# A change to a kernel

A Trainium2 kernel in raw Bass. Each change is traced through the code before it is run; then its result is given, and at the end why.

## The inputs

From the reference program:

~~~python
kernel_name = 'mk_gnn_preln_d2_gnn_r32_72d554'
~~~

The reference program's inputs, by name, type and shape:

~~~text
x: float32 [3125, 256]
src: int32 [53125]
dst: int32 [53125]
edge_attr_64: float32 [53125, 64]
L0_gnn_W1: float32 [64, 256]
L0_gnn_b1: float32 [256]
L0_gnn_W2: float32 [256, 256]
L0_gnn_b2: float32 [256]
L0_gnn_U1: float32 [512, 256]
L0_gnn_c1: float32 [256]
L0_gnn_U2: float32 [256, 256]
L0_gnn_c2: float32 [256]
L1_gnn_W_in: float32 [256, 256]
L1_gnn_b_in: float32 [256]
L1_gnn_W_out: float32 [256, 256]
L1_gnn_b_out: float32 [256]
~~~

## The kernel

This version passes the check below. Parts that the changes do not touch are left out, as marked.

~~~python
import concourse.bass as bass
from concourse import mybir
from contextlib import ExitStack
FP32 = mybir.dt.float32
FP16 = mybir.dt.float16
BF16 = mybir.dt.bfloat16
I32 = mybir.dt.int32
U32 = mybir.dt.uint32
ALU = mybir.AluOpType
ACT = mybir.ActivationFunctionType
AX = mybir.AxisListType
N_NODES = 3125
N_EDGES = 53125
D = 256
R = 64
P = 125
NT = N_NODES // P
EC = N_EDGES // P
NSTEPS = 6
EPS = 1e-5
WIN = 128
GW = 2
GRP = WIN * GW
NG = (N_EDGES + NT * (GRP - 1)) // GRP
NG += NG % 2
TG = 2
TURNS = NG // TG
NW = TG * GW
# ... lines 29 to 32 left out
HALF = D // 2
MSG_SCALE = 1024.0
COLS = 256
LOW = 2048.0
class Link:
    def __init__(self, eng, sem):
        self.eng, self.sem, self.n = eng, sem, 0
# ... lines 40 to 43 left out
def prepare(nc, t, x, src, dst, h_dram):
    with ExitStack() as ctx:
        sb = lambda n, s, d: ctx.enter_context(nc.sbuf_tensor(n, s, d))
        sem = lambda n: ctx.enter_context(nc.semaphore(n))
        xs = sb("xs", [P, NT, D], FP32)
        hs = sb("hs", [P, NT, D], FP32)
        stats = sb("stats", [P, NT, 6], FP32)
        mv = sb("mv", [P, NT, 2], FP32)
        rstd = sb("rstd", [P, NT], FP32)
        nmr = sb("nmr", [P, NT], FP32)
        here = sb("here", [CHK, (N_EDGES - 1) // CHK], I32)
        after = sb("after", [CHK, (N_EDGES - 1) // CHK], I32)
# ... lines 56 to 62 left out
        ps = ctx.enter_context(nc.psum_tensor("ps_sort", [128, 512], FP32))
        made, chain, var_ready, std_ready, norm_ready, h_ready, h_out = (
            sem(n) for n in ("made", "prep_chain", "var_ready", "std_ready", "norm_ready", "h_ready", "h_out"))
# ... lines 66 to 83 left out
        def _(pool):
# ... lines 85 to 92 left out
            pool.affine_select(out=t.ident[:, :], in_=t.ident[:, :], compare_op=ALU.not_equal, fill=1.0,
                               base=0, pattern=[[-1, 128]], channel_multiplier=1).then_inc(made, 1)
            pool.affine_select(out=t.before[:, :], in_=t.before[:, :], compare_op=ALU.is_gt, fill=0.0,
                               base=0, pattern=[[1, 128]], channel_multiplier=-1).then_inc(made, 1)
# ... lines 97 to 101 left out
        def _(pe):
# ... lines 103 to 108 left out
        def _(act):
# ... lines 110 to 112 left out
            for n in range(NT):
                last = nc.scalar.activation(hs[:, n, :], xs[:, n, :], ACT.Relu, bias=nmr[:, n:n + 1],
                                            scale=rstd[:, n:n + 1])
# ... lines 116 to 118 left out
        def _(dve):
# ... lines 120 to 186 left out
def edge_sort(nc, t, src, attr, in_order):
    with ExitStack() as ctx:
        sb = lambda n, s, d: ctx.enter_context(nc.sbuf_tensor(n, s, d))
        sem = lambda n: ctx.enter_context(nc.semaphore(n))
# ... lines 191 to 200 left out
        ids_in, chain, filled, passed = (sem("s_" + n) for n in ("ids_in", "chain", "filled", "passed"))
# ... lines 202 to 208 left out
        def _(sp):
# ... lines 210 to 222 left out
        def _(pool):
            pool.memset(t.gate_cell[:, :], 0.0).then_inc(passed, 1)
            def scatter(q, turn):
# ... lines 226 to 228 left out
                for s in range(SLOT):
                    at = slot_pos[:, q, s:s + 1].bitcast(U32)
                    for to, what in zip(in_order, (slot_src[:, q, s:s + 1], slot_dst[:, q, s:s + 1], attrs[:, q, s, :])):
                        to = to if len(to.shape) == 2 else to.rearrange("(n o) -> n o", o=1)
# ... lines 233 to 242 left out
        def _(dve):
            v = nc.vector
            def fill(c, q, turn, landed):
# ... lines 246 to 250 left out
                v.tensor_copy(slot_pos[:, q, :], pos_i[:, bass.ds(c * SLOT, SLOT)]).then_inc(filled, 1)
            with dve.If(dve.value_load(t.unsorted[0:1, 0:1], min_val=0, max_val=N_EDGES) > 0):
# ... lines 253 to 256 left out
                with dve.Fori(0, NT) as b:
                    v.tensor_scalar(hot[:, :], t.bucket[:, :], t.cols[0:P, bass.ds(b, 1)], None, ALU.is_equal).then_inc(chain, 1)
                    dve.wait_ge(chain, b * 4 + (n2 + 1))
                    v.tensor_tensor_scan(rank[:, :], hot[:, :], zeros[:, :], t.base[:, bass.ds(b, 1)], ALU.add, ALU.add).then_inc(chain, 1)
                    dve.wait_ge(chain, b * 4 + (n2 + 2))
                    v.tensor_tensor(hot[:, :], hot[:, :], rank[:, :], ALU.mult).then_inc(chain, 1)
                    dve.wait_ge(chain, b * 4 + (n2 + 3))
                    v.tensor_tensor(pos[:, :], pos[:, :], hot[:, :], ALU.add).then_inc(chain, 1)
                    dve.wait_ge(chain, b * 4 + (n2 + 4))
                link.n = n2 + 4 * NT
                link(v.tensor_copy(pos_i[:, :], pos[:, :]))
                dve.wait_ge(ids_in, 16)
                fill(0, 0, None, 16)
                fill(1, 1, None, 16)
                with dve.Fori(1, HALVES) as k:
                    fill(2 * k, 0, k, 16 * k + 16)
                    fill(2 * k + 1, 1, k, 16 * k + 16)
                fill(NCH - 1, 0, HALVES, 16 * HALVES + 16)
                dve.wait_ge(chain, link.n + 2 * NCH)
class Turn:
    def __init__(self, k, c):
        self.n, self.half, self.slot = 2 * k + c, k + c // 2, c % 2
def need(eng, sem, value):
    if not isinstance(value, int) or value > 0:
# ... lines 281 to 294 stand in the diff
    v = nc.vector
    hi, rest = work[:, 0, :], work[:, 1, :]
    acc = work[:, 2, :]
    link(v.tensor_copy(parts[:, :], row[:, :]))
    link(v.tensor_copy(hi, parts[:, :]))
    link(v.tensor_scalar(acc, hi, t.ident[0:3, 0:1], None, ALU.mult))
    link(v.tensor_tensor(rest, row[:, :], hi, ALU.subtract))
    link(v.tensor_copy(parts[:, :], rest))
    link(v.tensor_copy(hi, parts[:, :]))
    link(v.scalar_tensor_tensor(out=acc, in0=hi, scalar=t.ident[0:3, 1:2], in1=acc, op0=ALU.mult, op1=ALU.add))
    link(v.tensor_tensor(rest, rest, hi, ALU.subtract))
    link(v.scalar_tensor_tensor(out=acc, in0=rest, scalar=t.ident[0:3, 2:3], in1=acc, op0=ALU.mult, op1=ALU.add))
    link(v.tensor_copy(parts[:, :], acc))
def edge_messages(nc, t, h_dram, src, dst, attr, in_order, W1, b1, W2, b2):
    with ExitStack() as ctx:
        sb = lambda n, s, d: ctx.enter_context(nc.sbuf_tensor(n, s, d))
        pb = lambda n, s: ctx.enter_context(nc.psum_tensor(n, s, FP32))
        sem = lambda n: ctx.enter_context(nc.semaphore(n))
# ... lines 313 to 318 left out
        at = sb("attr_tile", [128, 2, NW, R], FP32)
# ... lines 320 to 324 left out
        sg = sb("sg", [128, 2, 2, 2 * WIN], FP32)
        hid = sb("hid", [128, 2, 2, 2 * WIN], FP32)
        gate = sb("gate", [128, NW, D], FP32)
# ... lines 328 to 331 left out
        psT = pb("psT", [128, 512])
# ... lines 333 to 342 left out
        DEPTH = 4
# ... lines 344 to 346 left out
        def _(sp):
# ... lines 348 to 354 left out
            def loads(src, dst, attr):
                def step(back):
                    g = back(0)
                    if g is None:
                        return
                    need(sp, turned, g.n - 1)
                    need(sp, ids_ready, g.n - 1)
                    for u in range(TG):
                        row = sp.value_load(t.group_row[0:1, bass.ds(g.n * TG + u, 1)], min_val=0, max_val=N_EDGES - GRP)
                        rows = bass.ds(row, GRP)
                        pairs = lambda a: a[rows].rearrange("(p j) -> p j", j=GW)
                        sp.dma_start(ids[:, g.slot, 0, u, :], pairs(src)).then_inc(rec_in[g.slot], 16)
                        sp.dma_start(ids[:, g.slot, 1, u, :], pairs(dst)).then_inc(rec_in[g.slot], 16)
                        sp.dma_start(at[:, g.slot, u * GW:(u + 1) * GW, :],
                                     attr[rows, :].rearrange("(p j) c -> p j c", j=GW)).then_inc(rec_in[g.slot], 16)
# ... lines 370 to 375 left out
        def _(pool):
            pool.memset(t.gate_cell[:, :], 0.0).then_inc(passed, 1)
            def step(back):
                g = back(0)
                if g is None:
                    return
                need(pool, msg_ready, g.n - 1)
                pool.wait_ge(ids_ready, g.n + 1)
                pool.wait_ge(passed, g.n + 1)
                pool.tensor_tensor(t.gate_cell[:, 1:2], t.gate_cell[:, 0:1], t.gate_cell[:, 0:1], ALU.add).then_inc(passed, 1)
                for j in range(NW):
                    pool.indirect_dma_start(
                        out=hg[:, g.slot, j, :], out_offset=None, in_=h_dram[:, :],
                        in_offset=bass.IndirectOffsetOnAxis(ap=src_i[:, g.slot, j:j + 1].bitcast(U32), axis=0)
                    ).then_inc(hg_in[g.slot], 16)
            pipeline(pool, TURNS, DEPTH, step)
        @block.tensor
        def _(pe):
# ... lines 394 to 437 left out
        def _(act):
# ... lines 439 to 464 left out
        def _(dve):
# ... lines 466 to 473 left out
            def step(back):
# ... lines 475 to 513 left out
                if g is not None:
                    for u in range(TG):
# ... lines 516 to 520 left out
                        v.tensor_tensor(at_b, at_b, psA[0:P, u:u + 1, 0:D + 1], ALU.add).then_inc(sum_added, 1)
            pipeline(dve, TURNS, DEPTH, step)
            dve.wait_ge(sum_added, TG * TURNS)
def node_update(nc, t, x, h_dram, x1_dram, U1, c1, U2, c2):
    with ExitStack() as ctx:
        sb = lambda n, s, d: ctx.enter_context(nc.sbuf_tensor(n, s, d))
        pb = lambda n, s: ctx.enter_context(nc.psum_tensor(n, s, FP32))
        sem = lambda n: ctx.enter_context(nc.semaphore(n))
# ... lines 529 to 534 left out
        cat = sb("cat", [P, 2, 2, D], FP32)
        h = sb("h_all", [P, NT, D], FP32)
        catT = sb("catT", [128, 2, 4, P], FP32)
        sg = sb("sgu", [128, 2, P], FP32)
        hid = sb("hidu", [128, 2, P], FP32)
        psT = pb("psT1", [128, 4, P])
# ... lines 541 to 549 stand in the diff
        block = ctx.enter_context(nc.Block())
        @block.sync
        def _(sp):
            sp.dma_start(u1[:, :, :], U1.rearrange("(m p) n -> p m n", p=128)).then_inc(w_in, 16)
            sp.dma_start(u2[:, :, :], U2.rearrange("(m p) n -> p m n", p=128)).then_inc(w_in, 16)
            sp.dma_start(c1c[:, :], c1.rearrange("(m p) -> p m", p=128), allow_slow_non_contiguous=True).then_inc(w_in, 16)
            for r in range(3):
                sp.dma_start(c2r[r:r + 1, :], c2.rearrange("(o n) -> o n", o=1)).then_inc(w_in, 16)
            sp.dma_start(h[:, :, :], h_dram.rearrange("(n p) d -> p n d", p=P)).then_inc(xh_in, 16)
            sp.dma_start(t.x1[:, :, :], x.rearrange("(n p) d -> p n d", p=P)).then_inc(xh_in, 16)
            sp.wait_ge(x1_ready, NT)
            sp.dma_start(x1_dram.rearrange("(n p) d -> p n d", p=P), t.x1[:, :, :]).then_inc(stored, 16)
            sp.wait_ge(stored, 16)
        @block.gpsimd
        def _(pool):
            pool.wait_ge(xh_in, 32)
            def step(back):
                g = back(0)
                if g is not None:
                    need(pool, turned, g.n - 1)
                    pool.tensor_copy(cat[:, g.slot, 0, :], h[:, bass.ds(g.n, 1), :].rearrange("p o d -> p (o d)")).then_inc(sums_set, 1)
                    pool.tensor_copy(cat[:, g.slot, 1, :], t.sums[:, bass.ds(g.n, 1), 0:D].rearrange("p o d -> p (o d)")).then_inc(sums_set, 1)
            pipeline(pool, NT, DEPTH, step)
        @block.tensor
        def _(pe):
# ... lines 575 to 603 left out
        def _(act):
            act.wait_ge(w_in, 6 * 16)
            def step(back):
                g = back(0)
                if g is not None:
                    act.wait_ge(turned, g.n + 1)
                    need(act, up_done, g.n - 1)
                    nc.scalar.copy(catT[:, g.slot, 0:2, :], psT[:, 0:2, :])
                    nc.scalar.mul(catT[:, g.slot, 2:4, :], psT[:, 2:4, :], 1.0 / MSG_SCALE).then_inc(copied, 1)
                g = back(1)
                if g is not None:
                    act.wait_ge(up_done, g.n + 1)
                    need(act, hid_ready, g.n)
                    for m in range(2):
                        last = nc.scalar.activation(sg[:, m, :], psU[:, m, :], ACT.Sigmoid, bias=c1c[:, m:m + 1])
                    last.then_inc(sig_ready, 1)
            pipeline(act, NT, DEPTH, step)
        @block.vector
        def _(dve):
            link = Link(dve, chain)
            v = nc.vector
            dve.wait_ge(w_in, 6 * 16)
            split_row(nc, link, t, c2p, c2r, c2w)
            dve.sem_inc(b_split, 1)
            dve.wait_ge(xh_in, 32)
            v.tensor_tensor(t.x1[:, :, :], t.x1[:, :, :], h[:, :, :], ALU.add).then_inc(base_ready, 1)
            dve.wait_ge(base_ready, 1)
            def step(back):
                g = back(1)
                if g is not None:
                    dve.wait_ge(sig_ready, g.n + 1)
                    need(dve, down_done, g.n)
                    for m in range(2):
                        last = v.scalar_tensor_tensor(out=hid[:, m, :], in0=psU[:, m, :], scalar=c1c[:, m:m + 1],
                                                      in1=sg[:, m, :], op0=ALU.add, op1=ALU.mult)
                    last.then_inc(hid_ready, 1)
                g = back(2)
                if g is not None:
# ... lines 642 to 650 stand in the diff
        pb = lambda n, s: ctx.enter_context(nc.psum_tensor(n, s, FP32))
        sem = lambda n: ctx.enter_context(nc.semaphore(n))
        wi = sb("wi", [128, 2, D], FP32)
# ... lines 654 to 673 stand in the diff
        @block.sync
        def _(sp):
            sp.dma_start(wi[:, :, :], Win.rearrange("(m p) n -> p m n", p=128)).then_inc(w_in, 16)
            for r in range(3):
                sp.dma_start(bir[r:r + 1, :], bin_.rearrange("(o n) -> o n", o=1)).then_inc(w_in, 16)
            sp.wait_ge(scaled, 1)
            sp.dma_start(y_dram.rearrange("(n p) d -> p n d", p=P), y[:, :, :]).then_inc(stored, 16)
            sp.wait_ge(stored, 16)
        @block.gpsimd
        def _(pool):
            pool.memset(big[:, :], 0.0).then_inc(max_all, 1)
            pool.wait_ge(max_ready, 1)
            pool.partition_all_reduce(big[:, 1:2], big[:, 0:1], 128, bass.bass_isa.ReduceOp.max).then_inc(max_all, 1)
# ... lines 687 to 710 stand in the diff
            nc.scalar.activation(rstd[:, :], nmr[:, :], ACT.Sqrt).then_inc(std_ready, 1)
            act.wait_ge(norm_ready, 1)
# ... lines 713 to 736 stand in the diff
            dve.wait_ge(std_ready, 1)
            v.scalar_tensor_tensor(out=nmr[:, :], in0=mv[:, :, 0], scalar=-1.0, in1=rstd[:, :],
                                   op0=ALU.mult, op1=ALU.mult).then_inc(norm_ready, 1)
            dve.wait_ge(w_in, 4 * 16)
            split_row(nc, link, t, bip, bir, biw)
            dve.sem_inc(b_split, 1)
# ... lines 743 to 758 stand in the diff
            dve.wait_ge(max_all, 2)
            bits = lambda c: big[:, c:c + 1].bitcast(I32)
            link(v.tensor_scalar(bits(2), bits(1), 0x7F800000, None, ALU.bitwise_and))
            link(v.tensor_scalar(t.scale[:, 0:1].bitcast(I32), bits(2), -1.0, float((254 + 13) << 23), ALU.mult, ALU.add))
            link(v.tensor_scalar(t.scale[:, 1:2].bitcast(I32), bits(2), float(13 << 23), None, ALU.subtract))
            v.tensor_scalar(y[:, :, :], y[:, :, :], t.scale[0:P, 0:1], None, ALU.mult).then_inc(scaled, 1)
PIECE = 500
NPIECE = -(-N_NODES // PIECE)
def count_edges(nc, t):
    with ExitStack() as ctx:
        sb = lambda n, s, d: ctx.enter_context(nc.sbuf_tensor(n, s, d))
        sem = lambda n: ctx.enter_context(nc.semaphore(n))
# ... lines 771 to 778 left out
        ps = [ctx.enter_context(nc.psum_tensor(f"ps_count{i}", [128, 512], FP32)) for i in range(NPIECE)]
        chain, part_ready, key_ready, window_done, block_done, taken = (
            sem("c_" + n) for n in ("chain", "part_ready", "key_ready", "window_done", "block_done", "taken"))
# ... lines 782 to 786 left out
        def _(pool):
# ... lines 788 to 791 left out
        def _(pe):
# ... lines 793 to 805 left out
            def step(back):
                g = back(0)
                if g is None:
                    return
                for j in range(GW):
                    pe.wait_ge(key_ready, g.n * GW + j + 1)
                    if j == 0:
                        pe.wait_ge(part_ready, g.n + 1)
                        opens = pe.value_load(t.opens[0:1, bass.ds(g.n, 1)], min_val=0, max_val=1)
                        with pe.If(opens > 0):
                            multiply(g, j, True)
                        with pe.Else():
                            multiply(g, j, False)
                    else:
                        multiply(g, j, False)
# ... lines 821 to 832 left out
        def _(act):
            def step(back):
                g = back(0)
                if g is not None:
                    take(act, g, range(BY_ACT), taken, nc.scalar.copy)
# ... lines 838 to 840 left out
        def _(dve):
# ... lines 842 to 856 left out
            def step(back):
                g, before = back(0), back(1)
                if g is not None:
                    need(dve, block_done, (g.n - 1) * NPIECE)
                    for j in range(GW):
                        last = v.tensor_scalar(hot_part[:, g.slot, j, :], t.cols[:, 0:128], part[:, bass.ds(g.n * GW + j, 1)],
                                               None, ALU.is_equal)
                    last.then_inc(part_ready, 1)
                    for j in range(GW):
                        v.tensor_scalar(hot_key[:, g.slot, j, :], cols_h[:, :], key[:, bass.ds(g.n * GW + j, 1)],
                                        None, ALU.is_equal).then_inc(key_ready, 1)
                if before is not None:
                    take(dve, before, range(BY_ACT, NPIECE), taken_v, v.tensor_copy)
            pipeline(dve, NG, 1, step)
            dve.wait_ge(taken_v, NG * (NPIECE - BY_ACT))
def degrees(nc, t):
    with ExitStack() as ctx:
        inv = ctx.enter_context(nc.sbuf_tensor("inv", [P, NT], FP32))
        chain = ctx.enter_context(nc.semaphore("d_chain"))
        block = ctx.enter_context(nc.Block())
        @block.vector
        def _(dve):
            link = Link(dve, chain)
            v = nc.vector
            link(v.tensor_scalar(inv[:, :], t.sums[:, :, D], 1.0 / MSG_SCALE, 1.0, ALU.mult, ALU.max))
            for i in range(NSTEPS):
                link(v.tensor_scalar(t.inv_deg[:, 1, i, :], inv[:, :], float(i + 1), None, ALU.mult))
                link(v.reciprocal(t.inv_deg[:, 0, i, :], t.inv_deg[:, 1, i, :]))
                link(v.tensor_scalar(t.inv_deg[:, 1, i, :], t.inv_deg[:, 0, i, :], 1.0 / LOW, None, ALU.mult))
def diffusion(nc, t, y_dram, d_dram):
    with ExitStack() as ctx:
        sb = lambda n, s, d: ctx.enter_context(nc.sbuf_tensor(n, s, d))
        sem = lambda n: ctx.enter_context(nc.semaphore(n))
        term = [sb(f"term{i}", [P, NT, 2 * HALF], FP16) for i in range(2)]
        acc = sb("acc", [P, NT, HALF], FP32)
        low = sb("low_sum", [P, 2, HALF], FP32)
        val = sb("val", [P, 2, HALF], FP32)
        rest = sb("rest", [P, 2, HALF], FP32)
        ps = [ctx.enter_context(nc.psum_tensor(f"ps_term{i}", [128, 512], FP32)) for i in range(2)]
        names = ["chain", "y_in", "product", "low_ready", "val_ready", "high_ready", "rest_ready", "term_ready", "acc_ready", "stored"]
        chain, y_in, product, low_ready, val_ready, high_ready, rest_ready, term_ready, acc_ready, stored = (
            sem("f_" + n) for n in names)
# ... lines 899 to 985 stand in the diff
        pb = lambda n, s: ctx.enter_context(nc.psum_tensor(n, s, FP32))
        sem = lambda n: ctx.enter_context(nc.semaphore(n))
        wo = sb("wo", [128, 2, D], FP32)
# ... lines 989 to 1006 stand in the diff
            for r in range(3):
                sp.dma_start(bor[r:r + 1, :], bout.rearrange("(o n) -> o n", o=1)).then_inc(w_in, 16)
            def step(back):
# ... lines 1010 to 1054 stand in the diff
            dve.wait_ge(w_in, 4 * 16)
            split_row(nc, link, t, bop, bor, bow)
            dve.sem_inc(b_split, 1)
            def step(back):
                g = back(1)
                if g is not None:
# ... lines 1061 to 1068 stand in the diff
    dram = lambda n, s: nc.dram_tensor(n, s, FP32).ap()
    h_dram = dram("h_nodes", [N_NODES, D])
    in_order = (nc.dram_tensor("src_in_order", [N_EDGES], I32).ap(), nc.dram_tensor("dst_in_order", [N_EDGES], I32).ap(),
                dram("attr_in_order", [N_EDGES, R]))
    x1_dram = dram("x1_nodes", [N_NODES, D])
    y_dram = dram("y_nodes", [N_NODES, D])
    d_dram = dram("diffused", [N_NODES, D])
    t = Tables()
    with ExitStack() as ctx:
        sb = lambda n, s, d: ctx.enter_context(nc.sbuf_tensor(n, s, d))
        t.ident = sb("ident", [128, 128], FP32)
        t.before = sb("before", [128, 128], FP32)
        t.ones = sb("ones", [128, 128], FP32)
        t.ones_h = sb("ones_h", [128, 128], BF16)
        t.gate_cell = sb("gate_cell", [1, 2], FP32)
        t.cols = sb("cols", [128, COLS], FP32)
        t.place_i = sb("place_i", [128, TG, GW], I32)
        t.place = sb("place", [128, TG, GW], FP32)
        t.opens = sb("opens", [128, NG], I32)
        t.closes = sb("closes", [128, NG], I32)
        t.group_row = sb("group_row", [128, NG], I32)
        t.group_bucket = sb("group_bucket", [128, NG], FP32)
        t.group_bucket_i = sb("group_bucket_i", [128, NG], I32)
        t.bucket_node = sb("bucket_node", [128, NG], FP32)
        t.group_skip = sb("group_skip", [128, NG], FP32)
        t.unsorted = sb("unsorted", [128, 1], I32)
        t.scale = sb("scale", [128, 2], FP32)
        t.inv_deg = sb("inv_deg", [P, 2, NSTEPS, NT], FP32)
        with ExitStack() as edges:
            t.dst_i = edges.enter_context(nc.sbuf_tensor("dst_i", [P, EC], I32))
            t.dst_f = edges.enter_context(nc.sbuf_tensor("dst_f", [P, EC], FP32))
            t.bucket = edges.enter_context(nc.sbuf_tensor("bucket", [P, EC], FP32))
            t.base = edges.enter_context(nc.sbuf_tensor("base", [P, NT], FP32))
            t.cols_i = edges.enter_context(nc.sbuf_tensor("cols_i", [128, COLS], I32))
            prepare(nc, t, x, src, dst, h_dram)
            edge_sort(nc, t, src, attr, in_order)
        t.src_of = sb("src_of", [128, NG * GW], FP32)
        t.local_of = sb("local_of", [128, NG * GW], FP32)
# ... lines 1107 to 1112 stand in the diff
            node_input(nc, t, y_dram, Win, bin_)
        with ExitStack() as graph:
            t.counts = graph.enter_context(nc.sbuf_tensor("counts", [128, NT * N_NODES + 8], FP16))
            count_edges(nc, t)
            diffusion(nc, t, y_dram, d_dram)
        node_output(nc, t, x1_dram, d_dram, Wout, bout, out)
_INS = ["x", "src", "dst", "edge_attr_64", "L0_gnn_W1", "L0_gnn_b1", "L0_gnn_W2", "L0_gnn_b2", "L0_gnn_U1", "L0_gnn_c1",
# ... lines 1120 to 1138 left out
~~~

## The check

Each version is built for the chip and then run in the instruction-level simulator with its race detector on. The run must end, and the outputs must be finite and agree with the reference within bounds. A version can fail by a data race, a semaphore race, a deadlock, NaN or inf, wrong values, a read of memory that it has not written, or a refusal by the build. The simulator fills memory that was never written with NaN and refuses most reads of bytes that still belong to an earlier tile. The race detector takes semaphore waits and drains, with what follows from them, as order. Queue order serves between TensorE's matmuls and transposes, except in the row-tile case below; on another engine it does not order a compute instruction's write after an earlier compute instruction's read, whatever the distance. It also counts as data races, when nothing orders them, two engines on one PSUM bank and 32-partition quadrant, reads included; two matmuls from different row tiles of one tiling mode into one bank and quadrant; and two Pool instructions in which different Q7 cores both read or both write the same 16 partitions, the cores being counted from each operand's start partition. A wait on an engine's compute instruction covers its earlier compute instructions. Most reads of SBUF or PSUM bytes last written under another tensor's name are refused, padding included.

## Change 1, to the kernel above

~~~diff
--- before.py
+++ after.py
@@ -281,14 +281,15 @@
         eng.wait_ge(sem, value)
 def pipeline(eng, count, depth, step):
     first = 2 * ((depth + 3) // 2)
-    pairs = (count - first) // 2
+    pairs = max(0, (count - first) // 2)
     def peeled(s):
         step(lambda d: Turn(0, s - d) if 0 <= s - d < count else None)
     for s in range(first):
         peeled(s)
-    with eng.Fori(0, pairs) as k:
-        for c in (first, first + 1):
-            step(lambda d: Turn(k, c - d))
+    if pairs > 0:
+        with eng.Fori(0, pairs) as k:
+            for c in (first, first + 1):
+                step(lambda d: Turn(k, c - d))
     for s in range(first + 2 * pairs, count + depth):
         peeled(s)
 def split_row(nc, link, t, parts, row, work):
@@ -541,9 +542,9 @@
         psU = pb("psU", [128, 2, P])
         psV = pb("psV", [128, 512])
         names = ["w_in", "b_split", "chain", "sums_set", "turned", "copied", "up_done", "sig_ready", "hid_ready",
-                 "down_done", "base_ready", "x1_ready"]
+                 "down_done", "base_ready", "x1_ready", "stats_ready"]
         (w_in, b_split, chain, sums_set, turned, copied, up_done, sig_ready, hid_ready,
-         down_done, base_ready, x1_ready) = (sem("u_" + n) for n in names)
+         down_done, base_ready, x1_ready, stats_ready) = (sem("u_" + n) for n in names)
         xh_in = sem("xh_in")
         stored = sem("x1_stored")
         DEPTH = 2
@@ -642,9 +643,16 @@
                     one = lambda a: a.rearrange("p (o d) -> p o d", o=1)
                     x1 = t.x1[:, bass.ds(g.n, 1), :]
                     dve.wait_ge(down_done, g.n + 1)
+                    need(dve, x1_ready, g.n)
                     v.tensor_tensor(x1, x1, one(psV[0:P, 0:D]), ALU.add).then_inc(x1_ready, 1)
-            pipeline(dve, NT, DEPTH, step)
-            dve.wait_ge(x1_ready, NT)
+                g = back(3)
+                if g is not None:
+                    if isinstance(g.n, int) and g.n == NT - 1:
+                        dve.wait_ge(x1_ready, NT)
+                    v.bn_stats(t.moments[:, bass.ds(g.n, 1), :].rearrange("p o d -> p (o d)"),
+                               t.x1[:, bass.ds(g.n, 1), :].rearrange("p o d -> p (o d)")).then_inc(stats_ready, 1)
+            pipeline(dve, NT, DEPTH + 1, step)
+            dve.wait_ge(stats_ready, NT)
 def node_input(nc, t, y_dram, Win, bin_):
     with ExitStack() as ctx:
         sb = lambda n, s, d: ctx.enter_context(nc.sbuf_tensor(n, s, d))
@@ -654,20 +662,19 @@
         bir = sb("bir", [3, D], FP32)
         biw = sb("biw", [3, 3, D], FP32)
         bip = sb("bip", [3, D], BF16)
-        stats = sb("stats2", [P, NT, 6], FP32)
         mv = sb("mv2", [P, NT, 2], FP32)
         rstd = sb("rstd2", [P, NT], FP32)
         nmr = sb("nmr2", [P, NT], FP32)
-        h2 = sb("h2", [P, 2, D], FP32)
-        hT = sb("hT", [128, 2, 2, P], FP32)
-        sg = sb("sgi", [P, D], FP32)
+        h2 = sb("h2", [P, 2, CH, D], FP32)
+        hT = sb("hT", [128, 2, 2 * CH * P], FP32)
+        sg = sb("sgi", [P, CH, D], FP32)
         y = sb("y", [P, NT, D], FP32)
         big = sb("big", [128, 4], FP32)
-        psT = pb("psT2", [128, 4, P])
-        psY = pb("psY", [128, 512])
+        psT = pb("psT2", [128, 3, 512])
+        psY = pb("psY", [128, 3, 512])
         names = ["w_in", "b_split", "chain", "var_ready", "std_ready", "norm_ready", "h_ready", "turned", "copied", "in_done",
                  "sig_ready", "y_ready", "max_ready", "max_all", "scaled", "stored"]
-        (w_in, b_split, chain, var_ready, std_ready, norm_ready, h_ready, turned, copied, in_done,
+        (w_in, b_split, chain, var_ready, std_ready, norm_ready, h_ready, turned_, copied, in_done,
          sig_ready, y_ready, max_ready, max_all, scaled, stored) = (sem("i_" + n) for n in names)
         DEPTH = 1
         block = ctx.enter_context(nc.Block())
@@ -687,24 +694,21 @@
             pool.wait_ge(max_all, 2)
         @block.tensor
         def _(pe):
-            pe.wait_ge(w_in, 4 * 16)
-            pe.wait_ge(b_split, 1)
             def step(back):
                 g = back(0)
                 if g is not None:
                     pe.wait_ge(h_ready, g.n + 1)
                     need(pe, copied, g.n)
-                    for m in range(2):
-                        last = nc.tensor.transpose(psT[:, m, :], h2[:, g.slot, m * 128:(m + 1) * 128], t.ident[0:P, 0:P])
-                    last.then_inc(turned, 1)
+                    turn_chunk(nc, psT, h2[:, g.slot, :, :], t.ident).then_inc(turned_, 1)
                 g = back(1)
                 if g is not None:
+                    if isinstance(g.n, int) and g.n == 0:
+                        pe.wait_ge(w_in, 4 * 16)
+                        pe.wait_ge(b_split, 1)
                     pe.wait_ge(copied, g.n + 1)
                     need(pe, y_ready, g.n)
-                    for m in range(2):
-                        nc.tensor.matmul(psY[0:P, 0:D], hT[:, g.slot, m, :], wi[:, m, :], start=(m == 0), stop=False)
-                    nc.tensor.matmul(psY[0:P, 0:D], t.ones_h[0:3, 0:P], bip[:, :], start=False, stop=True).then_inc(in_done, 1)
-            pipeline(pe, NT, DEPTH, step)
+                    multiply_chunk(nc, psY, hT[:, g.slot, :], wi, t.ones_h, bip).then_inc(in_done, 1)
+            pipeline(pe, NCHUNK, DEPTH, step)
         @block.scalar
         def _(act):
             act.wait_ge(var_ready, 1)
@@ -713,24 +717,26 @@
             def step(back):
                 g = back(0)
                 if g is not None:
-                    need(act, turned, g.n - 1)
-                    nc.scalar.activation(h2[:, g.slot, :], t.x1[:, bass.ds(g.n, 1), :].rearrange("p o d -> p (o d)"), ACT.Relu,
-                                         bias=nmr[:, bass.ds(g.n, 1)], scale=rstd[:, bass.ds(g.n, 1)]).then_inc(h_ready, 1)
+                    need(act, turned_, g.n - 1)
+                    for n in range(CH):
+                        at = bass.ds(g.n * CH + n, 1)
+                        last = nc.scalar.activation(h2[:, g.slot, n, :], t.x1[:, at, :].rearrange("p o d -> p (o d)"), ACT.Relu,
+                                                    bias=nmr[:, at], scale=rstd[:, at])
+                    last.then_inc(h_ready, 1)
                 g = back(1)
                 if g is not None:
                     act.wait_ge(in_done, g.n + 1)
                     need(act, y_ready, g.n)
-                    nc.scalar.activation(sg[:, :], psY[0:P, 0:D], ACT.Sigmoid).then_inc(sig_ready, 1)
-            pipeline(act, NT, DEPTH, step)
+                    for of, to in products(psY, sg[:, :, :]):
+                        last = nc.scalar.activation(to, of, ACT.Sigmoid)
+                    last.then_inc(sig_ready, 1)
+            pipeline(act, NCHUNK, DEPTH, step)
         @block.vector
         def _(dve):
             link = Link(dve, chain)
             v = nc.vector
             for n in range(NT):
-                last = v.bn_stats(stats[:, n, :], t.x1[:, n, :])
-            link(last)
-            for n in range(NT):
-                last = v.bn_aggr(mv[:, n, :], stats[:, n, :])
+                last = v.bn_aggr(mv[:, n, :], t.moments[:, n, :])
             link(last)
             link(v.tensor_scalar(rstd[:, :], mv[:, :, 1], EPS, None, ALU.add))
             v.reciprocal(nmr[:, :], rstd[:, :]).then_inc(var_ready, 1)
@@ -743,16 +749,20 @@
             def step(back):
                 g = back(0)
                 if g is not None:
-                    dve.wait_ge(turned, g.n + 1)
+                    dve.wait_ge(turned_, g.n + 1)
                     need(dve, in_done, g.n - 1)
-                    v.tensor_copy(hT[:, g.slot, :, :], psT[:, 0:2, :]).then_inc(copied, 1)
+                    for of, to in turned(psT, hT[:, g.slot, :]):
+                        last = v.tensor_copy(to, of)
+                    last.then_inc(copied, 1)
                 g = back(1)
                 if g is not None:
                     dve.wait_ge(sig_ready, g.n + 1)
-                    one = lambda a: a.rearrange("p (o d) -> p o d", o=1)
-                    v.tensor_tensor(y[:, bass.ds(g.n, 1), :], one(psY[0:P, 0:D]), one(sg[:, :]), ALU.mult).then_inc(y_ready, 1)
-            pipeline(dve, NT, DEPTH, step)
-            dve.wait_ge(y_ready, NT)
+                    of_chunk = y[:, bass.ds(g.n * CH, CH), :]
+                    for (of, gate), (_, to) in zip(products(psY, sg[:, :, :]), products(psY, of_chunk)):
+                        last = v.tensor_tensor(to, of, gate, ALU.mult)
+                    last.then_inc(y_ready, 1)
+            pipeline(dve, NCHUNK, DEPTH, step)
+            dve.wait_ge(y_ready, NCHUNK)
             dve.wait_ge(max_all, 1)
             link(v.tensor_reduce(big[0:P, 0:1], y[:, :, :], AX.XY, ALU.max, apply_absolute_value=True))
             v.tensor_scalar(big[0:P, 0:1], big[0:P, 0:1], 2.0 ** -100, 2.0 ** 100, ALU.max, ALU.min).then_inc(max_ready, 1)
@@ -899,87 +909,121 @@
         y_v = y_dram.rearrange("(n p) (c d) -> c p n d", p=P, c=2)
         d_v = d_dram.rearrange("(n p) (c d) -> c p n d", p=P, c=2)
         PER = NT * NSTEPS
+        PAIRS = NSTEPS // 2
+        one = lambda a: a.rearrange("p (o d) -> p o d", o=1)
         block = ctx.enter_context(nc.Block())
         def steps(eng, do):
             for c in range(2):
                 for i in range(NSTEPS):
                     at = (c * NSTEPS + i) * NT
                     for n in range(3):
-                        do(c, i, Turn(0, n), at, n == 0)
+                        do(c, i, Turn(0, n), at)
                     with eng.Fori(0, (NT - 3) // 2) as k:
                         for m in (3, 4):
-                            do(c, i, Turn(k, m), at, False)
+                            do(c, i, Turn(k, m), at)
         @block.sync
         def _(sp):
             for c in range(2):
                 if c:
                     sp.wait_ge(stored, 16)
                 sp.dma_start(acc[:, :, :], y_v[c]).then_inc(y_in, 16)
-                sp.wait_ge(acc_ready, (c + 1) * (PER + 1))
+                sp.wait_ge(acc_ready, (c + 1) * PER)
                 sp.dma_start(d_v[c], acc[:, :, :]).then_inc(stored, 16)
             sp.wait_ge(stored, 32)
         @block.tensor
         def _(pe):
-            def do(c, i, g, at, first):
-                if first:
-                    if i == 0:
-                        pe.wait_ge(acc_ready, c * (PER + 1) + 1)
-                n = g.n + at
-                q = (g.slot + at) % 2
-                need(pe, val_ready, n - 1)
-                for k in range(NT):
-                    if first and i > 0:
-                        pe.wait_ge(term_ready, at - NT + k + 1)
-                    last = nc.tensor.matmul(ps[q][:, 0:2 * HALF], t.counts[0:P, bass.ds(g.n * N_NODES + k * P, 128)],
-                                            term[i % 2][:, k, :], start=(k == 0), stop=(k == NT - 1))
-                last.then_inc(product, 1)
-            steps(pe, do)
+            with pe.Fori(0, 2 * PAIRS) as r:
+                for odd in range(2):
+                    for n in range(NT):
+                        m = odd * NT + n
+                        if m >= 2:
+                            pe.wait_ge(val_ready, r * (2 * NT) + (m - 1))
+                        for k in range(NT):
+                            if n == 0:
+                                pe.wait_ge(term_ready, r * (2 * NT) + (odd * NT + k + 1))
+                            last = nc.tensor.matmul(ps[m % 2][:, 0:2 * HALF],
+                                                    t.counts[0:P, n * N_NODES + k * P:n * N_NODES + k * P + 128],
+                                                    term[odd][:, k, :], start=(k == 0), stop=(k == NT - 1))
+                        last.then_inc(product, 1)
         @block.scalar
         def _(act):
-            def do(c, i, g, at, first):
+            def do(c, i, g, at):
                 n = g.n + at
                 q = (g.slot + at) % 2
                 act.wait_ge(product, n + 1)
                 need(act, val_ready, n - 1)
                 nc.scalar.activation(low[:, q, :], ps[q][0:P, HALF:2 * HALF], ACT.Copy,
                                      scale=t.inv_deg[:, 1, i, bass.ds(g.n, 1)]).then_inc(low_ready, 1)
-                act.wait_ge(val_ready, n + 1)
-                one = lambda a: a.rearrange("p (o d) -> p o d", o=1)
-                nc.scalar.copy(term[(i + 1) % 2][:, bass.ds(g.n, 1), 0:HALF], one(val[:, q, :])).then_inc(high_ready, 1)
-                act.wait_ge(rest_ready, n + 1)
-                nc.scalar.mul(term[(i + 1) % 2][:, bass.ds(g.n, 1), HALF:2 * HALF], one(rest[:, q, :]), LOW).then_inc(term_ready, 1)
+                if i < NSTEPS - 1:
+                    made = term[(i + 1) % 2]
+                    act.wait_ge(val_ready, n + 1)
+                    nc.scalar.copy(made[:, bass.ds(g.n, 1), 0:HALF], one(val[:, q, :])).then_inc(high_ready, 1)
+                    act.wait_ge(rest_ready, n - c * NT + 1)
+                    nc.scalar.mul(made[:, bass.ds(g.n, 1), HALF:2 * HALF], one(rest[:, q, :]), LOW).then_inc(term_ready, 1)
             steps(act, do)
         @block.vector
         def _(dve):
             link = Link(dve, chain)
             v = nc.vector
-            def do(c, i, g, at, first):
-                if first and i == 0:
-                    dve.wait_ge(y_in, 16 * (c + 1))
-                    if c:
-                        dve.wait_ge(product, at)
-                        dve.wait_ge(term_ready, at)
-                    link(v.tensor_copy(term[0][:, :, 0:HALF], acc[:, :, :]))
-                    link(v.tensor_tensor(term[1][:, :, :].bitcast(FP32), acc[:, :, :], term[0][:, :, 0:HALF], ALU.subtract))
-                    v.tensor_scalar(term[0][:, :, HALF:2 * HALF], term[1][:, :, :].bitcast(FP32), LOW, None,
-                                    ALU.mult).then_inc(acc_ready, 1)
-                    dve.wait_ge(acc_ready, c * (PER + 1) + 1)
+            def split_y(c):
+                dve.wait_ge(y_in, 16 * (c + 1))
+                if c:
+                    dve.wait_ge(product, PER)
+                    dve.wait_ge(term_ready, PER)
+                link(v.tensor_copy(term[0][:, :, 0:HALF], acc[:, :, :]))
+                link(v.tensor_tensor(term[1][:, :, :].bitcast(FP32), acc[:, :, :], term[0][:, :, 0:HALF], ALU.subtract))
+                v.tensor_scalar(term[0][:, :, HALF:2 * HALF], term[1][:, :, :].bitcast(FP32), LOW, None,
+                                ALU.mult).then_inc(term_ready, NT)
+                dve.wait_ge(term_ready, c * PER + NT)
+            def do(c, i, g, at):
+                if i == 0 and isinstance(g.n, int) and g.n == 0:
+                    split_y(c)
                 n = g.n + at
                 q = (g.slot + at) % 2
-                one = lambda a: a.rearrange("p (o d) -> p o d", o=1)
                 dve.wait_ge(low_ready, n + 1)
-                need(dve, term_ready, n - 1)
+                if i == NSTEPS - 1 or (c and i == 0):
+                    dve.wait_ge(acc_ready, n - 1)
+                if i == NSTEPS - 1:
+                    dve.wait_ge(term_ready, (c + 1) * PER + min(g.n - 1, 0) if isinstance(g.n, int) else (c + 1) * PER)
+                elif not (isinstance(n, int) and n < 2):
+                    dve.wait_ge(term_ready, c * PER + NT + i * NT + g.n - 1)
                 v.scalar_tensor_tensor(out=val[:, q, :], in0=ps[q][0:P, 0:HALF], scalar=t.inv_deg[:, 0, i, bass.ds(g.n, 1)],
                                        in1=low[:, q, :], op0=ALU.mult, op1=ALU.add).then_inc(val_ready, 1)
-                dve.wait_ge(high_ready, n + 1)
-                v.tensor_tensor(rest[:, q, :], val[:, q, :], term[(i + 1) % 2][:, bass.ds(g.n, 1), 0:HALF].rearrange("p o d -> p (o d)"),
-                                ALU.subtract).then_inc(rest_ready, 1)
-                if i:
-                    dve.wait_ge(acc_ready, n - NT + c + 2)
+                if i < NSTEPS - 1:
+                    dve.wait_ge(high_ready, n - c * NT + 1)
+                    v.tensor_tensor(rest[:, q, :], val[:, q, :], term[(i + 1) % 2][:, bass.ds(g.n, 1), 0:HALF].rearrange("p o d -> p (o d)"),
+                                    ALU.subtract).then_inc(rest_ready, 1)
+                else:
+                    dve.wait_ge(val_ready, n + 1)
+                if i > 0:
+                    dve.wait_ge(acc_ready, n - NT + 1)
                 a = acc[:, bass.ds(g.n, 1), :]
                 v.tensor_tensor(a, a, one(val[:, q, :]), ALU.add).then_inc(acc_ready, 1)
             steps(dve, do)
-            dve.wait_ge(acc_ready, 2 * (PER + 1))
+            dve.wait_ge(acc_ready, 2 * PER)
+CH = 5
+NCHUNK = NT // CH
+def turn_chunk(nc, psT, src, ident):
+    for u in range(2 * CH):
+        last = nc.tensor.transpose(psT[:, u // 4, (u % 4) * P:(u % 4 + 1) * P],
+                                   src[:, u // 2, (u % 2) * 128:(u % 2 + 1) * 128], ident[0:P, 0:P])
+    return last
+def turned(psT, out):
+    full = 2 * CH // 4
+    return [(psT[:, 0:full, 0:4 * P], out[:, 0:full * 4 * P].rearrange("p (b c) -> p b c", b=full)),
+            (psT[:, full, 0:(2 * CH - 4 * full) * P], out[:, full * 4 * P:2 * CH * P])]
+def multiply_chunk(nc, psO, xT, w, ones, bias_parts):
+    for n in range(CH):
+        to = psO[0:P, n // 2, (n % 2) * D:(n % 2 + 1) * D]
+        for m in range(2):
+            u = 2 * n + m
+            nc.tensor.matmul(to, xT[:, u * P:(u + 1) * P], w[:, m, :], start=(m == 0), stop=False)
+        last = nc.tensor.matmul(to, ones[0:3, 0:P], bias_parts[:, :], start=False, stop=True)
+    return last
+def products(psO, tiles):
+    even = CH // 2
+    return [(psO[0:P, 0:even, :].rearrange("p b (h d) -> p (b h) d", h=2), tiles[:, 0:2 * even, :]),
+            (psO[0:P, even:even + 1, 0:D], tiles[:, 2 * even:CH, :])]
 def node_output(nc, t, x1_dram, d_dram, Wout, bout, out):
     with ExitStack() as ctx:
         sb = lambda n, s, d: ctx.enter_context(nc.sbuf_tensor(n, s, d))
@@ -989,18 +1033,19 @@
         bor = sb("bor", [3, D], FP32)
         bow = sb("bow", [3, 3, D], FP32)
         bop = sb("bop", [3, D], BF16)
-        dt_ = sb("d_tile", [P, 2, D], FP32)
-        x1 = sb("x1_tile", [P, 2, D], FP32)
-        dT = sb("dT", [128, 2, 2, P], FP32)
-        res = sb("res", [P, 2, D], FP32)
-        psT = pb("psT3", [128, 4, P])
-        psO = pb("psO", [128, 512])
-        names = ["w_in", "b_split", "chain", "turned", "copied", "out_done", "res_ready", "base_ready"]
-        w_in, b_split, chain, turned, copied, out_done, res_ready, base_ready = (sem("o_" + n) for n in names)
+        d_tile = sb("d_tile", [P, 2, CH, D], FP32)
+        x1 = sb("x1_tile", [P, 2, CH, D], FP32)
+        dT = sb("dT", [128, 2, 2 * CH * P], FP32)
+        res = sb("res", [P, 2, CH, D], FP32)
+        psT = pb("psT3", [128, 3, 512])
+        psO = pb("psO", [128, 3, 512])
+        names = ["w_in", "b_split", "chain", "turned", "copied", "out_done", "res_ready"]
+        w_in, b_split, chain, turned_, copied, out_done, res_ready = (sem("o_" + n) for n in names)
         d_in = [sem("d_in0"), sem("d_in1")]
         stored = [sem("out_stored0"), sem("out_stored1")]
         DEPTH = 1
         block = ctx.enter_context(nc.Block())
+        rows = lambda a, g: a.rearrange("(c n p) d -> c p n d", n=CH, p=P)[bass.ds(g.n, 1)].rearrange("o p n d -> (o p) n d")
         @block.sync
         def _(sp):
             sp.dma_start(wo[:, :, :], Wout.rearrange("(m p) n -> p m n", p=128)).then_inc(w_in, 16)
@@ -1010,45 +1055,44 @@
                 g = back(0)
                 if g is not None:
                     need(sp, res_ready, g.n - 1)
-                    need(sp, turned, g.n - 1)
-                    sp.dma_start(dt_[:, g.slot, :], d_dram[bass.ds(g.n * P, P), :]).then_inc(d_in[g.slot], 16)
-                    sp.dma_start(x1[:, g.slot, :], x1_dram[bass.ds(g.n * P, P), :]).then_inc(d_in[g.slot], 16)
+                    need(sp, turned_, g.n - 1)
+                    sp.dma_start(d_tile[:, g.slot, :, :], rows(d_dram, g)).then_inc(d_in[g.slot], 16)
+                    sp.dma_start(x1[:, g.slot, :, :], rows(x1_dram, g)).then_inc(d_in[g.slot], 16)
                 g = back(1)
                 if g is not None:
                     sp.wait_ge(res_ready, g.n + 1)
-                    sp.dma_start(out[bass.ds(g.n * P, P), :], res[:, g.slot, :]).then_inc(stored[g.slot], 16)
-            pipeline(sp, NT, DEPTH, step)
-            sp.wait_ge(stored[0], 16 * ((NT + 1) // 2))
-            sp.wait_ge(stored[1], 16 * (NT // 2))
+                    sp.dma_start(rows(out, g), res[:, g.slot, :, :]).then_inc(stored[g.slot], 16)
+            pipeline(sp, NCHUNK, DEPTH, step)
+            sp.wait_ge(stored[0], 16 * ((NCHUNK + 1) // 2))
+            sp.wait_ge(stored[1], 16 * (NCHUNK // 2))
         @block.tensor
         def _(pe):
-            pe.wait_ge(w_in, 4 * 16)
-            pe.wait_ge(b_split, 1)
             def step(back):
                 g = back(0)
                 if g is not None:
                     pe.wait_ge(d_in[g.slot], g.half * 32 + 32)
                     need(pe, copied, g.n)
-                    for m in range(2):
-                        last = nc.tensor.transpose(psT[:, m, :], dt_[:, g.slot, m * 128:(m + 1) * 128], t.ident[0:P, 0:P])
-                    last.then_inc(turned, 1)
+                    turn_chunk(nc, psT, d_tile[:, g.slot, :, :], t.ident).then_inc(turned_, 1)
                 g = back(1)
                 if g is not None:
+                    if isinstance(g.n, int) and g.n == 0:
+                        pe.wait_ge(w_in, 4 * 16)
+                        pe.wait_ge(b_split, 1)
                     pe.wait_ge(copied, g.n + 1)
                     need(pe, res_ready, g.n)
-                    for m in range(2):
-                        nc.tensor.matmul(psO[0:P, 0:D], dT[:, g.slot, m, :], wo[:, m, :], start=(m == 0), stop=False)
-                    nc.tensor.matmul(psO[0:P, 0:D], t.ones_h[0:3, 0:P], bop[:, :], start=False, stop=True).then_inc(out_done, 1)
-            pipeline(pe, NT, DEPTH, step)
+                    multiply_chunk(nc, psO, dT[:, g.slot, :], wo, t.ones_h, bop).then_inc(out_done, 1)
+            pipeline(pe, NCHUNK, DEPTH, step)
         @block.scalar
         def _(act):
             def step(back):
                 g = back(0)
                 if g is not None:
-                    act.wait_ge(turned, g.n + 1)
+                    act.wait_ge(turned_, g.n + 1)
                     need(act, out_done, g.n - 1)
-                    nc.scalar.activation(dT[:, g.slot, :, :], psT[:, 0:2, :], ACT.Copy, scale=t.scale[:, 1:2]).then_inc(copied, 1)
-            pipeline(act, NT, DEPTH, step)
+                    for of, to in turned(psT, dT[:, g.slot, :]):
+                        last = nc.scalar.activation(to, of, ACT.Copy, scale=t.scale[:, 1:2])
+                    last.then_inc(copied, 1)
+            pipeline(act, NCHUNK, DEPTH, step)
         @block.vector
         def _(dve):
             link = Link(dve, chain)
@@ -1061,8 +1105,10 @@
                     dve.wait_ge(out_done, g.n + 1)
                     dve.wait_ge(d_in[g.slot], g.half * 32 + 32)
                     need(dve, stored[g.slot], g.half * 16)
-                    nc.vector.tensor_tensor(res[:, g.slot, :], x1[:, g.slot, :], psO[0:P, 0:D], ALU.add).then_inc(res_ready, 1)
-            pipeline(dve, NT, DEPTH, step)
+                    for (of, old), (_, to) in zip(products(psO, x1[:, g.slot, :, :]), products(psO, res[:, g.slot, :, :])):
+                        last = nc.vector.tensor_tensor(to, old, of, ALU.add)
+                    last.then_inc(res_ready, 1)
+            pipeline(dve, NCHUNK, DEPTH, step)
 class Tables:
     pass
 def gnn_kernel(nc, x, src, dst, attr, W1, b1, W2, b2, U1, c1, U2, c2, Win, bin_, Wout, bout, out):
@@ -1107,6 +1153,7 @@
         with ExitStack() as nodes:
             t.sums = nodes.enter_context(nc.sbuf_tensor("sums", [P, NT, D + 1], FP32))
             edge_messages(nc, t, h_dram, src, dst, attr, in_order, W1, b1, W2, b2)
+            t.moments = nodes.enter_context(nc.sbuf_tensor("moments", [P, NT, 6], FP32))
             t.x1 = nodes.enter_context(nc.sbuf_tensor("x1", [P, NT, D], FP32))
             degrees(nc, t)
             node_update(nc, t, x, h_dram, x1_dram, U1, c1, U2, c2)
~~~

### Trace

1. Inventory, in diff order.
 - `pipeline`: `pairs` clamped at 0, `Fori` skipped when empty.
 - `node_update`: new semaphore `stats_ready`; new wait on `x1_ready`; `bn_stats` into `t.moments` at `back(3)`; Vector depth 3.
 - `node_input`: chunks of 5 tiles; `h2`, `hT`, `sg` enlarged; `psT` and `psY` three banks each; semaphore `turned_`; weight waits moved on the PE; `stats` removed.
 - `diffusion`: PE loop rewritten over `r` and `odd`; `term_ready`, `rest_ready`, `high_ready` and `acc_ready` recounted; `split_y` added.
 - New helpers `turn_chunk`, `turned`, `multiply_chunk`, `products`.
 - `node_output`: the same chunking, new `rows` view.
 - `gnn_kernel`: `moments` [125, 25, 6].

2. `pipeline` with count 5 and depth 1: `first` is 4, `pairs` is 0, then s = 4 and 5 are peeled. All five turns occur, with integer `g.n`. With count 25 and depth 3: `first` is 6, `pairs` is 9, s = 6..23 loop and 24..27 are peeled. Complete.

3. Does `bn_stats` read `x1` before the add lands? At step s, `need(dve, x1_ready, g.n)` with g.n = s-2 covers adds 0..s-3, and `bn_stats` reads tile s-3. At s = 26 it waits for 24 and reads 23. At s = 27 `back(2)` is None, and `dve.wait_ge(x1_ready, NT)` covers tile 24. `dve.wait_ge(stats_ready, NT)` then precedes `bn_aggr`, and `moments` is fully written under its own name.

4. `node_input` shapes. Ten transposes go to `psT[:, u // 4, (u % 4) * P...]`: 4 × 125 = 500 columns fit a 512-column bank, with two in the third. `turned` copies 2 × 500 and then 250, total 1250 = `2 * CH * P`. `multiply_chunk` reads u = 2n+m, matching node n and half m. `products` gives [125, 4, 256] and [125, 1, 256]. Six banks of eight are used.

5. Two accumulation groups share a `psY` bank. The Trainium skill says a starting matmul clears bits over the bank, not data. Group n finishes its three matmuls before n+1 starts, so nothing is lost.

6. `node_input` waits. Transposes g wait `copied` >= g; `hT` slot reuse waits `in_done` >= g-1; `h2` waits `turned_` >= g-1; `psY` and `sg` wait `y_ready` >= g. ScalarE reads `psY` before `sig_ready`, VectorE after it. At s = 1 the PE turns chunk 1 and then multiplies chunk 0 behind `w_in` and `b_split`; Vector raises `b_split` before its pipeline. No cycle. The name `turned` no longer collides, since the semaphores here are `turned_`.

7. `diffusion` counts. Per c, `split_y` adds 25 to `term_ready` and ScalarE adds 5 × 25, so 150 = `PER`. Step S = 2r + odd reads tiles counted 25S+1..25S+25, as the PE waits. `high_ready` and `rest_ready` reach 125 per c; for c = 1, n = 150 the wait is 150 - 25 + 1 = 126, correct. `acc_ready` is 150 per c, matching the sync engine.

8. Is `val` overwritten under a reader? In middle steps tile n waits `term_ready` for the mul of n-2, which follows ScalarE's copy of `val`. Vector's own add of n-2 precedes `val` n-1, whose completion is seen through `high_ready` at n-1. For i = 5, and for c = 1 with i = 0, `dve.wait_ge(acc_ready, n - 1)` covers it. These close.

9. `split_y(1)` overwrites `term[0]` and `term[1]`: waits of 150 on `product` and on `term_ready` cover the PE and ScalarE. The first add into `acc` follows `term_ready` >= c·150 + 25, after the split's reads.

10. PE reuse of the two PSUM tiles. Old: `need(pe, val_ready, n - 1)` for every n. New: `if m >= 2: pe.wait_ge(val_ready, r * (2 * NT) + (m - 1))`. Let N = 50r + m; the bank is `ps[m % 2]`, last used by N-2, so `val_ready` >= N-1 is required.
 - r = 0, m = 0 and 1: no predecessor.
 - r = 0, m = 2: waits 1, correct. m = 25: waits 24, correct. m = 49: waits 48, so vals 0..47 are done.
 - r = 1, m = 0: N = 50, bank `ps[0]`, predecessor N = 48. There is no `val_ready` wait.

11. Does the `term_ready` wait replace it? At n == 0, k = 0 the wait is `r * 50 + 0 + 0 + 1` = 51. Count 25 comes from `split_y`, 26..50 from step 0, and 51 from step 1's tile 0, which is N = 25. So 51 covers ScalarE only through N = 25. The tile for N = 48 supplies count 74, awaited only at k = 23. The `start` matmul at k = 0 has by then written `ps[0]`.

12. Does an earlier PE wait cover it transitively? The strongest is `val_ready` >= 48 at N = 49, covering the `val` of N = 47. ScalarE's `low` read and Vector's `val` read of N = 48 both touch `ps[0]` and both lie after it. PE queue order says nothing about those engines. The 25 matmuls of N = 49 leave time in practice, but time is not an ordering.

13. m = 1 for r = 1: N = 51 on `ps[1]` follows the k = 24 wait for 75, which implies `val` 49. That one closes. r = 3, m = 0 waits 151, reachable only through `split_y(1)`, which follows all of c = 0's Vector work; it closes too. r = 1, 2, 4 and 5 at m = 0 stay open.

14. `split_y` increments `term_ready` by `NT` at once. Vector and ScalarE both increment it, but ScalarE's first follows products that need 25, and Vector's second follows 150, so its waits are not ambiguous. The Trainium skill does not say that an increment of 25 is refused.

15. `node_output`: `rows` gives [125, 5, 256] per chunk. `d_tile` waits `turned_`, `x1` waits `res_ready`, `res` waits `stored` (chunk 2: half 1, 16), and `psO` waits `res_ready`. `tensor_tensor` has one PSUM input. Clean.

16. Weighing. Everything else closes. The open place is the first matmul of each even diffusion step with r = 1, 2, 4 or 5, writing a bank that ScalarE and VectorE read two tiles earlier. The values would probably survive on timing, but the detector counts waits as order, and none orders this pair. The forecast is a data race on `ps[0]`, first at N = 50; the remaining doubt is how the detector credits a semaphore that already stands above the awaited value.

Verdict before the run: it fails with a data race (chance of passing: 20 in 100).

### Result

The version failed with a data race.

~~~text
PsumBankConflict: PSUM bank conflict (core 0): PE WRITE(ps_term0) and the earlier DVE READ(ps_term0) both use PSUM bank 0, partitions 0-31, and nothing orders them: the earlier instruction is DVE instruction #2988 and engine PE is only synchronized with DVE instructions through #2985.
Prior Instruction I-7631 : DVE TensorScalarPtr out=[dt.float32@val_set:[[256, 125], [1, 128]]] in=[dt.float32@ps_term0_set:[[512, 125], [1, 128]], dt.float32@inv_deg_set:R[DVE_tmp_7636][[300, 125], [1, 1]], dt.float32@low_sum_set:[[256, 125], [1, 128]]] op0=AluOpType.mult reverse0=False op1=AluOpType.add reverse1=False apply_transpose=False is_tensor_scalar_addr=False is_scalar_tensor_tensor=True is_tensor_tensor_scan=False negate_second_output=False  update:S[f_val_ready]++1
Current Instruction I-5062 :  PE Matmult wait:S[f_term_ready]>=R[PE_tmp_5059] out=[dt.float32@ps_term0_set:[[512, 128], [1, 256]]] in=[dt.float16@term0_set:[[6400, 125], [1, 256]], dt.float16@counts_set:[[78133, 125], [1, 128]]] start_tensor_calc=True stop_tensor_calc=False tile_size=(128, 128) tile_position=(0, 0) 
~~~

## Trying a fix

Steps 10 to 13 found it: the PE write of `ps_term0` is N = 50. DVE #2988 fits the `val` of N = 48 and #2985 that of N = 47, three DVE instructions per tile. PE must await `f_val_ready` at 50r + 49 before leaving pass r.

~~~diff
--- before.py
+++ after.py
@@ -946,4 +946,5 @@
                                                     term[odd][:, k, :], start=(k == 0), stop=(k == NT - 1))
                         last.then_inc(product, 1)
+                pe.wait_ge(val_ready, r * (2 * NT) + (2 * NT - 1))
         @block.scalar
         def _(act):
~~~

The new wait covers the `val` of N = 50r + 48, and through `low_ready` ScalarE's read, before the next pass writes `ps[0]`. `ps[1]` stays covered by the later `term_ready` waits. The awaited counts, 49 to 299, need only products already issued, so no deadlock arises, and no count is negative. The remaining risk is a fault in `node_output`, which runs after the reported place; its waits and shapes recount cleanly. Chance of passing: 88 in 100.

The patched version passed the check.

The run confirms the new wait at the end of each pass, with no second fault; the patched version was not run on a chip. It cures the fault and keeps the change's loop. It gives up no legal overlap between passes. "PE must await `f_val_ready` at 50r + 49 before leaving pass r" is too wide: r = 0, 1, 3 and 4 need it, r = 2 is closed by `split_y(1)`, and r = 5 has no next pass.

## Why change 1 failed

The deciding rule, no unordered accesses by two engines to one bank and quadrant, stands in the check and on the Trainium skill's page "PSUM — Partial Sum Buffer", where an overlap raises an error and can corrupt the read on trn2. A chip is therefore exposed; whether the accesses overlap in time was not run. Before the change, `need(pe, val_ready, n - 1)` on each tile, counted across passes, protected the bank.

The trace in hindsight. The forecast was right. Steps 10 to 12 decided it, and their counts hold: 25 + 25 + 1 = 51 and 25 + 48 + 1 = 74. Step 13's split also holds: r = 3 is closed by `split_y(1)`, while m = 1 at r = 1 is closed by the wait for 75.

Two remarks were guesses on timing, not run: step 12's "leave time in practice" and step 16's "would probably survive". On step 16's doubt, no credit reached the later read; the message does not print the value at which the semaphore stood. The failing run stopped at its first conflict, so it showed nothing of the later even steps; the patched version passed with the wait in each pass.

To carry over. When a loop over reused PSUM tiles is folded into an outer hardware loop, check the first trips of each later outer pass: a guard such as `if m >= 2` drops the reuse wait there, and any other wait must be counted to the tile that last used that bank.
